# Ordering of the Pool-engine memsets that set up the mixer constants, with sel_bc packed into the upper partitions of the w_dt tensor

A Trainium2 kernel in raw Bass, reviewed for correctness before it was run.

## The reference

~~~python
import numpy as np
import jax
import jax.numpy as jnp
def _softmax(x, axis=-1):
    return jax.nn.softmax(x, axis=axis)
def _gelu(x):
    return jax.nn.gelu(x, approximate=True)
def _silu(x):
    return jax.nn.silu(x)
def _sigmoid(x):
    return jax.nn.sigmoid(x)
def _layernorm(x, axis=-1, eps=1e-05):
    m = jnp.mean(x, axis=axis, keepdims=True)
    v = jnp.var(x, axis=axis, keepdims=True)
    return (x - m) / jnp.sqrt(v + eps)
def _scatter_add(tgt, idx, src, axis=0):
    return tgt.at[idx].add(src)
def _segment_sum(src, seg, n):
    return jax.ops.segment_sum(src, seg, n)
kernel_name = 'mk_macaron_d1_jaxref_r4_614256'
def setup_inputs(seed: int=0):
    np.random.seed(seed)
    _w = jnp.asarray
    def _L0_attn_setup():
        import jax, jax.numpy as jnp
        import numpy as np
        D_MODEL = 256
        D_INNER = 512
        D_STATE = 16
        D_CONV = 4
        DT_RANK = 64
        EPS = 1e-05
        def _causal_depthwise_conv(x, conv_w, conv_b):
            B, L, C = x.shape
            xt = jnp.transpose(x, (0, 2, 1))
            xt = jnp.pad(xt, ((0, 0), (0, 0), (D_CONV - 1, 0)))
            k = conv_w[:, None, :]
            y = jax.lax.conv_general_dilated(xt, k, window_strides=(1,), padding='VALID', dimension_numbers=('NCH', 'OIH', 'NCH'), feature_group_count=C)
            y = y + conv_b[None, :, None]
            return jnp.transpose(y, (0, 2, 1))
        def _selective_scan(u, delta, A, Bm, Cm, D_param):
            dA = jnp.exp(delta[..., None] * A[None, None])
            dBu = delta[..., None] * Bm[:, :, None, :] * u[..., None]
            h0 = jnp.zeros((u.shape[0], u.shape[2], A.shape[1]), u.dtype)
            def step(h, inp):
                dA_t, dBu_t, c_t = inp
                h = dA_t * h + dBu_t
                y = jnp.einsum('bdn,bn->bd', h, c_t)
                return (h, y)
            xs = (jnp.moveaxis(dA, 1, 0), jnp.moveaxis(dBu, 1, 0), jnp.moveaxis(Cm, 1, 0))
            _, ys = jax.lax.scan(step, h0, xs)
            y = jnp.moveaxis(ys, 0, 1)
            return y + u * D_param[None, None]
        key = jax.random.key(seed)
        ks = jax.random.split(key, 10)
        B, L = (2, 256)
        w = lambda k, shape, s: jax.random.normal(k, shape, jnp.float32) * s
        A = jnp.tile(jnp.arange(1, D_STATE + 1, dtype=jnp.float32), (D_INNER, 1))
        return {'hidden_states': jax.random.normal(ks[0], (B, L, D_MODEL), jnp.float32), 'norm_w': jnp.ones((D_MODEL,), jnp.float32), 'norm_b': jnp.zeros((D_MODEL,), jnp.float32), 'in_proj_w': w(ks[1], (D_MODEL, 2 * D_INNER), 0.02), 'conv_w': w(ks[2], (D_INNER, D_CONV), 0.2), 'conv_b': jnp.zeros((D_INNER,), jnp.float32), 'x_proj_w': w(ks[3], (D_INNER, DT_RANK + 2 * D_STATE), 0.02), 'dt_proj_w': w(ks[4], (DT_RANK, D_INNER), 0.1), 'dt_proj_b': w(ks[5], (D_INNER,), 0.1), 'A_log': jnp.log(A), 'D_param': jnp.ones((D_INNER,), jnp.float32), 'out_proj_w': w(ks[6], (D_INNER, D_MODEL), 0.02)}
    _L0_attn_in = _L0_attn_setup()
    def _L0_ffn_setup():
        import jax, jax.numpy as jnp
        import numpy as np
        BLOCK = 16
        _GRID = jnp.array([0.0, 0.5, 1.0, 1.5, 2.0, 3.0, 4.0, 6.0], dtype=jnp.float32)
        _MID = jnp.array([0.25, 0.75, 1.25, 1.75, 2.5, 3.5, 5.0], dtype=jnp.float32)
        def fp4_quant_dequant(x):
            shape = x.shape
            xb = x.reshape(shape[:-1] + (shape[-1] // BLOCK, BLOCK))
            scale = jnp.max(jnp.abs(xb), axis=-1, keepdims=True) / 6.0
            scale = jnp.maximum(scale, jnp.float32(1e-12))
            xn = xb / scale
            idx = jnp.searchsorted(_MID, jnp.abs(xn))
            q = _GRID[idx] * jnp.sign(xn) * scale
            return q.reshape(shape)
        def fp4_linear(x, w):
            xq = fp4_quant_dequant(x)
            wq = fp4_quant_dequant(w)
            return jnp.einsum('bsk,nk->bsn', xq, wq)
        key = jax.random.key(seed)
        k1, k2, k3, k4 = jax.random.split(key, 4)
        H, I = (256, 704)
        x = jax.random.normal(k1, (4, 1024, H), dtype=jnp.float32)
        w_gate = jax.random.normal(k2, (I, H), dtype=jnp.float32) * 0.02
        w_up = jax.random.normal(k3, (I, H), dtype=jnp.float32) * 0.02
        w_down = jax.random.normal(k4, (H, I), dtype=jnp.float32) * 0.02
        return {'x': x, 'w_gate': w_gate, 'w_up': w_up, 'w_down': w_down}
    _L0_ffn_in = _L0_ffn_setup()
    _d = {'L0_attn_hidden_states': _L0_attn_in['hidden_states'], 'L0_attn_norm_w': _L0_attn_in['norm_w'], 'L0_attn_norm_b': _L0_attn_in['norm_b'], 'L0_attn_in_proj_w': _L0_attn_in['in_proj_w'], 'L0_attn_conv_w': _L0_attn_in['conv_w'], 'L0_attn_conv_b': _L0_attn_in['conv_b'], 'L0_attn_x_proj_w': _L0_attn_in['x_proj_w'], 'L0_attn_dt_proj_w': _L0_attn_in['dt_proj_w'], 'L0_attn_dt_proj_b': _L0_attn_in['dt_proj_b'], 'L0_attn_A_log': _L0_attn_in['A_log'], 'L0_attn_D_param': _L0_attn_in['D_param'], 'L0_attn_out_proj_w': _L0_attn_in['out_proj_w'], 'L0_ffn_w_gate': _L0_ffn_in['w_gate'], 'L0_ffn_w_up': _L0_ffn_in['w_up'], 'L0_ffn_w_down': _L0_ffn_in['w_down']}
    _x0 = _d['L0_attn_hidden_states']
    _d['L0_attn_hidden_states'] = jax.random.normal(jax.random.fold_in(jax.random.key(seed), 1), (8, 1024, 256), dtype=_x0.dtype)
    del _x0
    return _d
def reference(L0_attn_hidden_states, L0_attn_norm_w, L0_attn_norm_b, L0_attn_in_proj_w, L0_attn_conv_w, L0_attn_conv_b, L0_attn_x_proj_w, L0_attn_dt_proj_w, L0_attn_dt_proj_b, L0_attn_A_log, L0_attn_D_param, L0_attn_out_proj_w, L0_ffn_w_gate, L0_ffn_w_up, L0_ffn_w_down):
    def _L0_attn_ref(hidden_states, norm_w, norm_b, in_proj_w, conv_w, conv_b, x_proj_w, dt_proj_w, dt_proj_b, A_log, D_param, out_proj_w):
        import jax, jax.numpy as jnp
        import numpy as np
        D_MODEL = 256
        D_INNER = 512
        D_STATE = 16
        D_CONV = 4
        DT_RANK = 64
        EPS = 1e-05
        def _causal_depthwise_conv(x, conv_w, conv_b):
            B, L, C = x.shape
            xt = jnp.transpose(x, (0, 2, 1))
            xt = jnp.pad(xt, ((0, 0), (0, 0), (D_CONV - 1, 0)))
            k = conv_w[:, None, :]
            y = jax.lax.conv_general_dilated(xt, k, window_strides=(1,), padding='VALID', dimension_numbers=('NCH', 'OIH', 'NCH'), feature_group_count=C)
            y = y + conv_b[None, :, None]
            return jnp.transpose(y, (0, 2, 1))
        def _selective_scan(u, delta, A, Bm, Cm, D_param):
            dA = jnp.exp(delta[..., None] * A[None, None])
            dBu = delta[..., None] * Bm[:, :, None, :] * u[..., None]
            h0 = jnp.zeros((u.shape[0], u.shape[2], A.shape[1]), u.dtype)
            def step(h, inp):
                dA_t, dBu_t, c_t = inp
                h = dA_t * h + dBu_t
                y = jnp.einsum('bdn,bn->bd', h, c_t)
                return (h, y)
            xs = (jnp.moveaxis(dA, 1, 0), jnp.moveaxis(dBu, 1, 0), jnp.moveaxis(Cm, 1, 0))
            _, ys = jax.lax.scan(step, h0, xs)
            y = jnp.moveaxis(ys, 0, 1)
            return y + u * D_param[None, None]
        h = hidden_states
        mu = jnp.mean(h, axis=-1, keepdims=True)
        var = jnp.mean(jnp.square(h - mu), axis=-1, keepdims=True)
        h = (h - mu) * jax.lax.rsqrt(var + EPS) * norm_w + norm_b
        xz = h @ in_proj_w
        x, z = jnp.split(xz, 2, axis=-1)
        x = _causal_depthwise_conv(x, conv_w, conv_b)
        x = jax.nn.silu(x)
        A = -jnp.exp(A_log)
        xp = x @ x_proj_w
        dt_r = xp[..., :DT_RANK]
        Bm = xp[..., DT_RANK:DT_RANK + D_STATE]
        Cm = xp[..., DT_RANK + D_STATE:]
        delta = jax.nn.softplus(dt_r @ dt_proj_w + dt_proj_b)
        y = _selective_scan(x, delta, A, Bm, Cm, D_param)
        y = y * jax.nn.silu(z)
        return y @ out_proj_w
    def _L0_ffn_ref(x, w_gate, w_up, w_down):
        import jax, jax.numpy as jnp
        import numpy as np
        BLOCK = 16
        _GRID = jnp.array([0.0, 0.5, 1.0, 1.5, 2.0, 3.0, 4.0, 6.0], dtype=jnp.float32)
        _MID = jnp.array([0.25, 0.75, 1.25, 1.75, 2.5, 3.5, 5.0], dtype=jnp.float32)
        def fp4_quant_dequant(x):
            shape = x.shape
            xb = x.reshape(shape[:-1] + (shape[-1] // BLOCK, BLOCK))
            scale = jnp.max(jnp.abs(xb), axis=-1, keepdims=True) / 6.0
            scale = jnp.maximum(scale, jnp.float32(1e-12))
            xn = xb / scale
            idx = jnp.searchsorted(_MID, jnp.abs(xn))
            q = _GRID[idx] * jnp.sign(xn) * scale
            return q.reshape(shape)
        def fp4_linear(x, w):
            xq = fp4_quant_dequant(x)
            wq = fp4_quant_dequant(w)
            return jnp.einsum('bsk,nk->bsn', xq, wq)
        gate = fp4_linear(x, w_gate)
        y = fp4_linear(x, w_up)
        h = jax.nn.silu(gate) * y
        return fp4_linear(h, w_down)
    x = L0_attn_hidden_states
    x = x + 0.5 * _L0_ffn_ref(_layernorm(x, axis=-1), L0_ffn_w_gate, L0_ffn_w_up, L0_ffn_w_down)
    x = x + _L0_attn_ref(_layernorm(x, axis=-1), L0_attn_norm_w, L0_attn_norm_b, L0_attn_in_proj_w, L0_attn_conv_w, L0_attn_conv_b, L0_attn_x_proj_w, L0_attn_dt_proj_w, L0_attn_dt_proj_b, L0_attn_A_log, L0_attn_D_param, L0_attn_out_proj_w)
    x = x + 0.5 * _L0_ffn_ref(_layernorm(x, axis=-1), L0_ffn_w_gate, L0_ffn_w_up, L0_ffn_w_down)
    return x
_drawn_inputs = setup_inputs
def setup_inputs(seed=0):
    import zlib
    import numpy as np
    out = dict(_drawn_inputs(seed))
    spreads = {'L0_attn_norm_w': (1.0, 0.2),
     'L0_attn_norm_b': (0.0, 0.1),
     'L0_attn_conv_b': (0.0, 0.1),
     'L0_attn_D_param': (1.0, 0.2)}
    factors = {}
    for name, (base, spread) in spreads.items():
        noise = np.random.default_rng([zlib.crc32(name.encode()), seed]).standard_normal(out[name].shape)
        drawn = base * np.exp(spread * noise) if base else spread * noise
        out[name] = jnp.asarray(drawn.astype(out[name].dtype))
    for name, factor in factors.items():
        out[name] = (out[name] * factor).astype(out[name].dtype)
    return out
~~~

## The kernel before

This version failed with a data race:

~~~text
RaceCondition: Serialization hazard (Pool instruction with Q7 core 4 writing SBUF partitions 64-79 then Pool instruction with Q7 core 0 writing SBUF partitions 64-79): the earlier instruction is Pool instruction #12 and engine Pool is only synchronized with Pool instructions through #5 when the current instruction issues; two Q7 cores both reading, or both writing, the same 16 SBUF partitions at the same time can corrupt data and hang the Pool engine (seen on trn2 hardware). Make the Pool engine wait for the earlier instruction's completion before it issues the current one.
Earlier instruction:
I-1977 :  PL Memset out=[dt.float32@mix_zeros_set:[[12, 128], [1, 12]]] mode=Const constant=0 
Current instruction:
I-1978 :  PL Memset out=[dt.float32@mix_w_dt_and_sel_bc_set+32768:[[512, 64], [1, 256]]] mode=Const constant=0 
~~~

Parts that the change does not touch are left out, as marked.

~~~python
from contextlib import ExitStack
import concourse.bass as bass
from concourse import mybir
ALU = mybir.AluOpType
ACT = mybir.ActivationFunctionType
AX_X = mybir.AxisListType.X
F32 = mybir.dt.float32
BF16 = mybir.dt.bfloat16
P = 128
EPS = 1e-5
QBLOCK = 16
BELOW_ONE = 1.0 - 2.0**-23
KNEE = 2.0**22 * 77.0 / 64.0
ROOT = (0.17 * 2.0**22) ** 0.5
def span(eng, step, first, last, body, base):
    lo = body
    rounds = (last - body - lo) // body
    for i in range(first, lo):
        step(i, base + i)
    with eng.Fori(0, rounds) as it:
        for j in range(body):
            step(lo + j, it * body + (base + lo + j))
    for i in range(lo + rounds * body, last):
        step(i, base + i)
def blocks(ap):
    return ap.rearrange("p (n b) -> p n b", b=QBLOCK)
def spread(ap):
    return ap.unsqueeze(2).to_broadcast([ap.shape[0], ap.shape[1], QBLOCK])
class Alloc:
    def __init__(self, nc, ctx, prefix, at=None):
        self.nc, self.ctx, self.prefix, self.at = nc, ctx, prefix, at
    def sb(self, name, shape, dt=F32):
        if self.at is not None:
            size = 2 if dt == BF16 else 4
            for n in shape[1:]:
                size *= n
            t = self.nc.alloc_sbuf_tensor_at(self.prefix + name, shape, dt, offset=self.at)
            self.at += -(-size // 32) * 32
            return t
        return self.ctx.enter_context(self.nc.sbuf_tensor(self.prefix + name, shape, dt))
    def ps(self, name, shape, dt=F32):
        return self.ctx.enter_context(self.nc.psum_tensor(self.prefix + "ps_" + name, shape, dt))
    def sem(self, name):
        return self.nc.alloc_semaphore(name=self.prefix + name)
CHUNKS = 4
SLOTS = 16
NCH = 8
NST = 16
TAPS = 4
RANK = 64
QT = 256
RING = 8
class MixerConstants:
    def __init__(self, a, D, DI, XP):
        KD = D // P
        self.w_in = a.sb("w_in", [P, KD, 2 * DI])
        self.w_x = a.sb("w_x", [P, CHUNKS, XP])
        dt_sel = a.sb("w_dt_and_sel_bc", [P, DI])
        self.w_dt = dt_sel[0:RANK, :]
        self.sel_bc = dt_sel[RANK:P, 0:2 * P].rearrange("p (w n) -> p w n", w=2)
        self.w_out = a.sb("w_out", [P, CHUNKS, D])
        self.cw = a.sb("conv_w", [P, CHUNKS, TAPS])
        self.cb = a.sb("conv_b", [P, CHUNKS])
        self.dtb = a.sb("dt_b", [P, CHUNKS])
        self.dpar = a.sb("d_param", [P, CHUNKS])
        self.nw = a.sb("norm_w", [P, KD])
        self.nb = a.sb("norm_b", [P, KD])
        self.aneg = a.sb("a_neg", [P, DI // NCH])
        self.conv_diag = a.sb("conv_diag", [P, CHUNKS, TAPS, P])
        self.d_diag = a.sb("d_diag", [P, CHUNKS, P])
        self.sel = a.sb("sel", [P, 4, P], BF16)
        self.red = a.sb("red", [P, 4, 4, NCH])
        self.mhalf = a.sb("minus_half", [P, 2])
        self.one_eps = a.sb("one_and_eps", [P, 2])
        self.eps_sq = a.sb("eps_squared", [P, 2])
        self.minus = a.sb("minus_one", [P, 2])
        self.zeros = a.sb("zeros", [P, CHUNKS, TAPS - 1])
class Preparation:
    PARTS = ((0, 4), (4, 8), (8, 11))
    def __init__(self, nc, ctx, psum, ident, wgu, wd, wgu_out, wd_out, stored, const, weights, params, at):
        self.nc, self.psum, self.ident, self.const = nc, psum, ident, const
        self.wgu, self.wd, self.wgu_out, self.wd_out, self.stored = wgu, wd, wgu_out, wd_out, stored
        self.w_gate, self.w_up, self.w_down = weights
        self.params = params
        F, D = self.w_gate.shape
        self.F, self.D = F, D
        self.groups = 2 * F // P
        self.ND = D // P
        self.KD = -(-F // P)
        self.LASTK = F - (self.KD - 1) * P
        self.DI = params["conv_w"].shape[0]
        a = Alloc(nc, ctx, "prep_", at)
        widths = [(hi - lo) * D for lo, hi in self.PARTS] + [self.ND * F]
        self.raw = [a.sb(f"raw{w}", [P, n]) for w, n in enumerate(widths)]
        self.xn = [a.sb(f"scaled{w}", [P, n]) for w, n in enumerate(widths)]
        self.square = [a.sb(f"square{w}", [P, n], BF16) for w, n in enumerate(widths)]
        self.amax, self.scale, self.recip = ([a.sb(f"{name}{w}", [P, n // QBLOCK]) for w, n in enumerate(widths)]
                                             for name in ("amax", "scale", "recip"))
        self.alog = a.sb("a_log", [self.DI // NCH, P])
        self.alog_nd = a.sb("a_log_by_state", [self.DI // NCH, P])
        self.red8 = a.sb("red8", [P, NCH])
        self.end = a.at
        self.loaded = [a.sem(f"loaded{i}") for i in range(4)]
        self.dve_step = a.sem("dve_step")
        self.scales_done = a.sem("scales_done")
        self.divided = a.sem("divided")
        self.squared = a.sem("squared")
        self.quantised = a.sem("quantised")
        self.turned = a.sem("turned")
        self.kept = a.sem("kept")
        self.ident_zero = a.sem("ident_zero")
        self.ident_done = a.sem("ident_done")
        self.mixer_loaded = a.sem("mixer_loaded")
        self.const_step = a.sem("const_step")
        self.alog_turned = a.sem("alog_turned")
        self.alog_exp = a.sem("alog_exp")
        self.red8_done = a.sem("red8_done")
        self.alog_sorted = a.sem("alog_sorted")
        self.dve_steps = 0
        self.const_steps = 0
        self.mixer_loads = 16 * (6 + 3 * CHUNKS + 2 * (D // P))
    def rows(self, w, lo, hi):
        return w[lo:hi, :].rearrange("(s p) d -> p s d", p=min(P, hi - lo))
    def sync(self, sp, j):
        if j == -5:
            g = (self.F // P) * P
            half = self.F - g
            second = self.raw[1][:, :].rearrange("p (s d) -> p s d", d=self.D)
            sp.dma_start(second[:, 0:1, :], self.rows(self.w_gate, 512, g)).then_inc(self.loaded[1], 16)
            sp.dma_start(second[0:half, 1:2, :], self.rows(self.w_gate, g, self.F)).then_inc(self.loaded[1], 16)
            sp.dma_start(second[half:P, 1:2, :], self.rows(self.w_up, 0, P - half)).then_inc(self.loaded[1], 16)
            sp.dma_start(second[:, 2:4, :], self.rows(self.w_up, P - half, 3 * P - half)).then_inc(self.loaded[1], 16)
        if j == 0:
            const, p = self.const, self.params
            loads = [(const.w_in[:, :, :], p["in_proj_w"].rearrange("(k p) n -> p k n", p=P)),
                     (const.w_x[:, :, :], p["x_proj_w"].rearrange("(c p) n -> p c n", p=P)),
                     (const.w_dt[:, :], p["dt_proj_w"]),
                     (const.w_out[:, :, :], p["out_proj_w"].rearrange("(c p) n -> p c n", p=P)),
                     (const.cw[:, :, :], p["conv_w"].rearrange("(c p) j -> p c j", p=P)),
                     (self.alog[:, :], p["A_log"].rearrange("(g d) n -> g (d n)", d=NCH))]
            vectors = [(const.cb, p["conv_b"]), (const.dtb, p["dt_proj_b"]), (const.dpar, p["D_param"]),
                       (const.nw, p["norm_w"]), (const.nb, p["norm_b"])]
            for to, of in loads:
                sp.dma_start(to, of).then_inc(self.mixer_loaded, 16)
            for to, of in vectors:
                for k in range(to.shape[1]):
                    sp.dma_start(to[:, k:k + 1], of[k * P:(k + 1) * P].rearrange("(p a) -> p a", a=1))\
                      .then_inc(self.mixer_loaded, 16)
    def scalar_loads(self, act):
        half = P - (self.F - (self.F // P) * P)
        act.dma_start(self.raw[0][:, :].rearrange("p (s d) -> p s d", d=self.D), self.rows(self.w_gate, 0, 512))\
           .then_inc(self.loaded[0], 16)
        act.dma_start(self.raw[2][:, :].rearrange("p (s d) -> p s d", d=self.D),
                      self.rows(self.w_up, half + 2 * P, self.F)).then_inc(self.loaded[2], 16)
        act.dma_start(self.raw[3][:, :].rearrange("p (s f) -> p s f", s=self.ND),
                      self.w_down.rearrange("(s p) f -> p s f", p=P)).then_inc(self.loaded[3], 16)
    def dve_then(self, dve, ins):
        self.dve_steps += 1
        ins.then_inc(self.dve_step, 1)
        dve.wait_ge(self.dve_step, self.dve_steps)
    def block_scales(self, dve, w):
        V = self.nc.vector
        m, s, r = self.amax[w], self.scale[w], self.recip[w]
        dve.wait_ge(self.loaded[w], 64 if w == 1 else 16)
        self.dve_then(dve, V.tensor_reduce(m[:, :], blocks(self.raw[w][:, :]), AX_X, ALU.max,
                                           apply_absolute_value=True))
        self.dve_then(dve, V.tensor_scalar(s[:, :], m[:, :], 1.0 / 6.0, 1e-12, ALU.mult, ALU.max))
        self.dve_then(dve, V.reciprocal(r[:, :], s[:, :]))
        V.tensor_scalar(r[:, :], r[:, :], BELOW_ONE, None, ALU.mult).then_inc(self.scales_done, 1)
    def to_grid(self, dve, w):
        V = self.nc.vector
        xs, k = self.xn[w][:, :], self.square[w][:, :]
        dve.wait_ge(self.squared, w + 1)
        self.dve_then(dve, V.scalar_tensor_tensor(xs, k, KNEE, xs, ALU.add, ALU.add))
        self.dve_then(dve, V.scalar_tensor_tensor(xs, k, KNEE, xs, ALU.add, ALU.subtract, reverse1=True))
        V.tensor_tensor(blocks(self.raw[w][:, :]), blocks(xs), spread(self.scale[w][:, :]), ALU.mult)\
         .then_inc(self.quantised, 1)
    def vector(self, dve, j, point):
        at = (j, point)
        if at == (-3, 0):
            self.block_scales(dve, 0)
        elif at == (-2, 0):
            self.block_scales(dve, 1)
            self.block_scales(dve, 2)
            self.to_grid(dve, 0)
        elif at == (-1, 0):
            self.to_grid(dve, 1)
        elif at == (-1, 1):
            self.to_grid(dve, 2)
            self.block_scales(dve, 3)
        elif at == (0, 1):
            self.to_grid(dve, 3)
        elif at == (2, 0):
            dve.wait_ge(self.ident_done, 1)
            self.nc.vector.tensor_reduce(self.red8[:, :], self.ident[:, :].rearrange("p (n d) -> p d n", d=NCH),
                                         AX_X, ALU.add).then_inc(self.red8_done, 1)
    def pool_then(self, pool, ins):
        self.const_steps += 1
        ins.then_inc(self.const_step, 1)
        pool.wait_ge(self.const_step, self.const_steps)
    def divide(self, pool, w):
        pool.wait_ge(self.scales_done, w + 1)
        self.nc.gpsimd.tensor_tensor(blocks(self.xn[w][:, :]), blocks(self.raw[w][:, :]), spread(self.recip[w][:, :]),
                                     ALU.mult).then_inc(self.divided, 1)
    def gpsimd(self, pool, j):
        G, const, ident = self.nc.gpsimd, self.const, self.ident
        if j == -4:
            G.memset(ident[:, :], 0.0).then_inc(self.ident_zero, 1)
            pool.wait_ge(self.ident_zero, 1)
            G.affine_select(out=ident[:, :], in_=ident[:, :], compare_op=ALU.not_equal, fill=1.0,
                            base=0, pattern=[[-1, P]], channel_multiplier=1).then_inc(self.ident_done, 1)
            G.memset(const.mhalf[:, :], -0.5)
            G.memset(const.one_eps[:, :], 1.0 + EPS)
            G.memset(const.eps_sq[:, :], EPS * EPS)
            G.memset(const.minus[:, :], -1.0)
            G.memset(const.zeros[:, :, :], 0.0)
            G.memset(const.sel_bc[:, :, :], 0.0)
            G.memset(const.red[:, :, :, :], 0.0)
            self.pool_then(pool, G.memset(const.sel[:, :, :], 0.0))
        elif j == -3:
            self.divide(pool, 0)
        elif j == -2:
            self.divide(pool, 1)
            self.divide(pool, 2)
        elif j == 0:
            self.divide(pool, 3)
        elif 1 <= j <= 4:
            v = const.sel[:, j - 1, :].rearrange("p (n d) -> p n d", d=NCH)
            for s in range(3):
                self.pool_then(pool, G.affine_select(out=v, in_=v, compare_op=ALU.not_equal, fill=1.0,
                                                     base=-(32 * s + 8 * (j - 1)), pattern=[[0, NST], [-1, NCH]],
                                                     channel_multiplier=1))
        elif 5 <= j <= 6:
            v = const.sel_bc[:, j - 5, :].rearrange("p (n d) -> p n d", d=NCH)
            self.pool_then(pool, G.affine_select(out=v, in_=v, compare_op=ALU.not_equal, fill=1.0,
                                                 base=-(NST * (j - 5)), pattern=[[-1, NST], [0, NCH]],
                                                 channel_multiplier=1))
        elif j == 7:
            pool.wait_ge(self.red8_done, 1)
            for i in range(4):
                G.tensor_copy(const.red[:, i, i, :], self.red8[:, :])
    def bank_of(self, n):
        return (0, 5, 1, 2, 3, 7, 0, 5, 7)[n]
    def turn_part(self, pe, w):
        pe.wait_ge(self.quantised, w + 1)
        lo, hi = self.PARTS[w]
        for k in range(self.D // P):
            to = self.psum[:, self.bank_of(2 * w + k), :]
            for g in range(hi - lo):
                ins = self.nc.tensor.transpose(to[:, g * P:(g + 1) * P],
                                               self.raw[w][:, g * self.D + k * P:g * self.D + (k + 1) * P],
                                               self.ident[:, :])
            ins.then_inc(self.turned, 1)
    def tensor(self, pe, j, point):
        at = (j, point)
        if at == (-1, 0):
            pe.wait_ge(self.ident_done, 1)
            self.turn_part(pe, 0)
            self.turn_part(pe, 1)
        elif at == (0, 1):
            self.turn_part(pe, 2)
        elif at == (1, 0):
            pe.wait_ge(self.quantised, 4)
            pe.wait_ge(self.kept, 6)
            for n in range(3):
                to = self.psum[:, self.bank_of(6 + n), :]
                for i in range(2):
                    k = 2 * n + i
                    c = min(P, self.F - k * P)
                    for s in range(self.ND):
                        col = (i * self.ND + s) * P
                        ins = self.nc.tensor.transpose(to[0:c, col:col + P],
                                                       self.raw[3][:, s * self.F + k * P:s * self.F + k * P + c],
                                                       self.ident[:, :])
                ins.then_inc(self.turned, 1)
        elif at == (3, 0):
            pe.wait_ge(self.alog_sorted, 1)
            pe.wait_ge(self.kept, 9)
            n = self.DI // NCH
            self.nc.tensor.transpose(self.psum[:, 0, 0:n], self.alog_nd[:, :], self.ident[0:n, 0:n])\
                .then_inc(self.alog_turned, 1)
    def square_of(self, act, w):
        act.wait_ge(self.divided, w + 1)
        self.nc.scalar.activation(self.square[w][:, :], self.xn[w][:, :], ACT.Square, scale=ROOT)\
            .then_inc(self.squared, 1)
    def keep_part(self, act, w):
        lo, hi = self.PARTS[w]
        for k in range(self.D // P):
            n = 2 * w + k
            act.wait_ge(self.turned, n + 1)
            self.nc.scalar.activation(self.wgu[:, k, lo * P:hi * P], self.psum[:, self.bank_of(n), 0:(hi - lo) * P],
                                      ACT.Copy).then_inc(self.kept, 1)
    def scalar(self, act, j, point):
        at = (j, point)
        A, const = self.nc.scalar, self.const
        if at == (-3, 0):
            self.scalar_loads(act)
        elif at == (-2, 0):
            self.square_of(act, 0)
            self.square_of(act, 1)
        elif at == (-1, 0):
            self.keep_part(act, 0)
            self.square_of(act, 2)
        elif at == (-1, 1):
            self.keep_part(act, 1)
        elif at == (0, 0):
            self.keep_part(act, 2)
            act.wait_ge(self.kept, 6)
            act.dma_start(self.wgu_out, self.wgu[:, :, :]).then_inc(self.stored, 16)
        elif at == (0, 1):
            self.square_of(act, 3)
        elif at == (1, 0):
            two = self.ND * P
            for n in range(2):
                act.wait_ge(self.turned, 7 + n)
                A.activation(self.wd[:, 2 * n:2 * n + 2, :].rearrange("p k d -> p (k d)"),
                             self.psum[:, self.bank_of(6 + n), :], ACT.Copy).then_inc(self.kept, 1)
            act.wait_ge(self.turned, 9)
            last, L = self.bank_of(8), self.LASTK
            A.activation(self.wd[:, self.KD - 2, :], self.psum[:, last, 0:two], ACT.Copy)
            for half in range(2):
                ins = A.activation(self.wd[half * L:(half + 1) * L, self.KD - 1, :], self.psum[0:L, last, two:2 * two],
                                   ACT.Copy)
            ins.then_inc(self.kept, 1)
            act.wait_ge(self.kept, 9)
            act.dma_start(self.wd_out, self.wd[:, :, :]).then_inc(self.stored, 16)
        elif at == (2, 0):
            act.wait_ge(self.mixer_loaded, self.mixer_loads)
            A.activation(self.alog_nd[:, :].rearrange("g (n d) -> g n d", d=NCH),
                         self.alog[:, :].rearrange("g (d n) -> g n d", d=NCH), ACT.Copy).then_inc(self.alog_sorted, 1)
        elif at == (3, 1):
            act.wait_ge(self.alog_turned, 1)
            A.activation(const.aneg[:, :], self.psum[:, 0, 0:self.DI // NCH], ACT.Exp).then_inc(self.alog_exp, 1)
            act.wait_ge(self.alog_exp, 1)
            A.activation(const.aneg[:, :], const.aneg[:, :], ACT.Copy, scale=-1.0)
        elif point == 1 and 4 <= j < 4 + CHUNKS:
            c = j - 4
            act.wait_ge(self.ident_done, 1)
            A.activation(const.d_diag[:, c, :], self.ident[:, :], ACT.Copy, scale=const.dpar[:, c:c + 1])
            for t in range(TAPS):
                A.activation(const.conv_diag[:, c, t, :], self.ident[:, :], ACT.Copy, scale=const.cw[:, c, t:t + 1])
class FfnSignals:
    def __init__(self, a):
        self.x_loaded = [a.sem(f"x_loaded{r}") for r in range(8)]
        self.w_loaded = a.sem("w_loaded")
        self.weights_stored = a.sem("weights_stored")
        self.const_set = a.sem("const_set")
        self.stats_done = a.sem("stats_done")
        self.mv_done = a.sem("mv_done")
        self.var_eps = a.sem("var_eps")
        self.rstd_done = a.sem("rstd_done")
        self.mean_scaled = a.sem("mean_scaled")
        self.shift_done = a.sem("shift_done")
        self.xn_done = a.sem("xn_done")
        self.xm_done = a.sem("xm_done")
        self.xs_done = a.sem("xs_done")
        self.xrc_done = a.sem("xrc_done")
        self.xr_done = a.sem("xr_done")
        self.xt_done = a.sem("xt_done")
        self.xk_done = a.sem("xk_done")
        self.xmagic_done = a.sem("xmagic_done")
        self.xround_done = a.sem("xround_done")
        self.xq_done = a.sem("xq_done")
        self.x_turned = a.sem("x_turned")
        self.xT_kept = a.sem("xT_kept")
        self.gate_up_done = a.sem("gate_up_done")
        self.silu_done = a.sem("silu_done")
        self.h_done = a.sem("h_done")
        self.hm_done = a.sem("hm_done")
        self.hs_done = a.sem("hs_done")
        self.hrc_done = a.sem("hrc_done")
        self.hr_done = a.sem("hr_done")
        self.hn_done = a.sem("hn_done")
        self.hk_done = a.sem("hk_done")
        self.hmagic_done = a.sem("hmagic_done")
        self.hround_done = a.sem("hround_done")
        self.hq_done = a.sem("hq_done")
        self.h_turned = a.sem("h_turned")
        self.hT_kept = a.sem("hT_kept")
        self.down_done = a.sem("down_done")
        self.y_done = a.sem("y_done")
        self.y_stored = [a.sem(f"y_stored{r}") for r in range(4)]
        self.y_stats_done = a.sem("y_stats_done")
        self.y_mv_done = a.sem("y_mv_done")
        self.y_var_scaled = a.sem("y_var_scaled")
        self.y_var_done = a.sem("y_var_done")
        self.y_rstd_done = a.sem("y_rstd_done")
        self.y_mean_scaled = a.sem("y_mean_scaled")
        self.y_shift_done = a.sem("y_shift_done")
        self.yn_done = a.sem("yn_done")
        self.yn_stored = [a.sem(f"yn_stored{r}") for r in range(2)]
class Programs:
    def __init__(self, sync, vector, gpsimd, scalar, tensor):
        self.sync, self.vector, self.gpsimd, self.scalar, self.tensor = sync, vector, gpsimd, scalar, tensor
FIRST, REST = "first", "rest"
def bank(psum, first, count=1):
    return psum[:, first:first + count, :].rearrange("p a b -> p (a b)")
def ffn(nc, ctx, psum, call, sig, src, dst, ident, wgu, wd,
        at, late_at=None, prep=None, stored=None, wgu_in=None, wd_in=None, dst_normed=None, const=None, ahead=None):
    T, D = src.shape[0] // (2 * P), src.shape[1]
    F = wgu.shape[2] // 2
    NX, NH = D // QBLOCK, F // QBLOCK
    KX, KH = D // P, -(-F // P)
    LASTK = F - (KH - 1) * P
    base = call * T
    a = Alloc(nc, ctx, f"ffn{call + 1}_", at)
    x = a.sb("x", [P, 8, 2, D])
    stats = a.sb("stats", [P, 2, 6])
    mv = a.sb("mv", [P, 2, 2, 2])
    rstd = a.sb("rstd", [P, 2, 2])
    shift = a.sb("shift", [P, 2, 2])
    mhalf = a.sb("minus_half", [P, 2])
    minus = a.sb("minus_one", [P, 2])
    eps = a.sb("eps", [P, 2])
    xn = a.sb("xn", [P, 2, 2 * D])
    xt = a.sb("x_scaled", [P, 2 * D])
    xk = a.sb("x_square", [P, 2 * D], BF16)
    xm = a.sb("x_amax", [P, 2 * NX])
# ... lines 419 to 441 left out
    LATE = 0 if dst_normed is None else 2
# ... lines 443 to 446 left out
    LAST = (KH - 1) * P
    V = nc.vector
# ... lines 449 to 492 left out
    def vector(dve, part):
# ... lines 494 to 511 left out
        def step(j, i):
# ... lines 513 to 584 left out
            A = dst_normed is not None and on(j, i, -3)
# ... lines 586 to 608 left out
    def gpsimd(pool, part):
        G = nc.gpsimd
# ... lines 611 to 665 left out
    def scalar(act, part):
        A = nc.scalar
# ... lines 668 to 746 left out
    def tensor(pe, part):
        M = nc.tensor.matmul
# ... lines 749 to 836 left out
AHEAD, PLACES = 24, 5
FIRST_JOBS = [("T", 0), ("P", 0), ("P", 1), ("T", 1), ("C", 0), ("C", 1), ("C", 2), ("C", 3), ("P", 2), ("P", 3),
# ... lines 839 to 841 left out
FIRST_LOADS = {0: (0, 1), 5: (2,), 10: (3,)}
FIRST_SILU = {9: 0, 17: 1, 24: 2, 31: 3}
JOBS = [(0, "D", 2), (0, "D", 3), (1, "Z", 0), (2, "Z", 1), (4, "T", 0), (5, "P", 0), (6, "P", 1), (8, "O",
# ... lines 845 to 851 left out
PER_BATCH = {"T": 4, "P": 8, "C": 16, "X": 4, "B": 4, "D": 8, "Z": 8, "O": 4}
SILU_SLOTS = {13: 0, 26: 1, 37: 2, 45: 3}
LOAD_SLOTS = {0: (0, 1), 6: (2,), 15: (3,)}
LOG, ADD, SCALE = 2, 3, 4
CAST1, REST1, CAST2, CAST3 = 6, 7, 8, 9
SPREAD = 6
RES_SLOT = 50
SPREADS = 8
LATER = (0, 0, 0, 1)
STORE_SLOTS = {slot + 1: k for slot, kind, k in JOBS if kind == "O"}
GATE = 4
LAST_LOAD_SLOT = 48
LEAD = 2
QUAD = 6
EVERY, ASIDE_IN, ASIDE = 8, 6, 4
ASIDE_FROM = 104
# ... lines 868 to 888 left out
def mixer(nc, outer, psum, at, src, src_normed, dst, ident, B, const):
    N, D = src.shape
    L = N // B
    DI = CHUNKS * P
    XP = const.w_x.shape[2]
    KD = D // P
    SEL = 3 * 32
# ... lines 896 to 918 left out
    delta_dram = nc.dram_tensor("delta_rows", [2, DI, L], F32, kind="Internal").ap()
    du_dram = nc.dram_tensor("delta_u_rows", [2, CHUNKS, P - ASIDE_FROM, L], F32, kind="Internal").ap()
    S = a.sem
# ... lines 922 to 1022 left out
    def make(pe, r, R, kind, rel, n, bank):
# ... lines 1024 to 1051 left out
        elif kind == "B":
            which, h = divmod(n, 2)
            pe.wait_ge(taken["X"], b * 4 + 4)
            ins = nc.tensor.matmul(job, const.sel_bc[0:2 * NST, which, :],
                    xp[par][RANK:RANK + 2 * NST, h * 512:(h + 1) * 512], start=True, stop=True)
        elif kind == "D":
# ... lines 1058 to 1195 left out
    def run(block, after):
# ... lines 1197 to 1250 left out
        def _(pool):
            G = nc.gpsimd
# ... lines 1253 to 1280 left out
        def _(act):
            A = nc.scalar
# ... lines 1283 to 1328 left out
        def _(dve):
            V = nc.vector
# ... lines 1331 to 1371 left out
        def _(pe):
            M = nc.tensor.matmul
            def sum_quad(r, R, m, h):
# ... lines 1375 to 1380 left out
                for q in range(4):
                    ins = M(y[32 * q:32 * q + 32, :], const.red[:, i, :, :].rearrange("p a b -> p (a b)"),
                            w[:, (4 * m + q) % RING, h * 512:(h + 1) * 512],
                            start=(i == 0), stop=False, skip_group_check=True)
# ... lines 1385 to 1431 left out
def macaron_kernel(nc, hidden, norm_w, norm_b, in_proj_w, conv_w, conv_b, x_proj_w, dt_proj_w, dt_proj_b,
                   A_log, D_param, out_proj_w, w_gate, w_up, w_down, out):
    B, L, D = hidden.shape
    F = w_gate.shape[0]
    tokens = hidden.rearrange("b l d -> (b l) d")
    result = out.rearrange("b l d -> (b l) d")
    after_ffn1 = nc.dram_tensor("after_ffn1", [B * L, D], F32, kind="Internal").ap()
    normed = nc.dram_tensor("normed_ffn1", [B * L, D], F32, kind="Internal").ap()
    after_mixer = nc.dram_tensor("after_mixer", [B * L, D], F32, kind="Internal").ap()
    with ExitStack() as ctx:
# ... lines 1442 to 1446 left out
        wgu_fp4 = nc.dram_tensor("w_gate_up_fp4", shapes[0], F32, kind="Internal").ap()
        wd_fp4 = nc.dram_tensor("w_down_fp4", shapes[1], F32, kind="Internal").ap()
# ... lines 1449 to 1491 left out
_INS = ["L0_attn_hidden_states", "L0_attn_norm_w", "L0_attn_norm_b", "L0_attn_in_proj_w", "L0_attn_conv_w",
        "L0_attn_conv_b", "L0_attn_x_proj_w", "L0_attn_dt_proj_w", "L0_attn_dt_proj_b", "L0_attn_A_log",
        "L0_attn_D_param", "L0_attn_out_proj_w", "L0_ffn_w_gate", "L0_ffn_w_up", "L0_ffn_w_down"]
def kernel(**inputs):
# ... lines 1496 to 1502 left out
    for name in _INS:
        a = _np.ascontiguousarray(inputs[name])
        arrays[f"in_{name}_dram"] = a
        args.append(nc.dram_tensor(f"in_{name}_dram", a.shape, _mybir.dt.from_np(a.dtype), kind="ExternalInput").ap())
    shape = inputs["L0_attn_hidden_states"].shape
    args.append(nc.dram_tensor("out_0_dram", shape, _mybir.dt.float32, kind="ExternalOutput").ap())
# ... lines 1509 to 1512 left out
~~~

## The change

The mixer keeps `w_dt` in partitions 0-63 and the selector `sel_bc` in partitions 64-127 of one SBUF tensor, so some Pool instructions start at partition 64. The change clears `red` first and makes Pool wait for it. It then clears `sel_bc` behind its own wait and clears `sel` last. The half-height memset is thereby fenced from the full-height Pool work on both sides.

~~~diff
--- before.py
+++ after.py
@@ -213,10 +213,10 @@
             G.memset(const.one_eps[:, :], 1.0 + EPS)
             G.memset(const.eps_sq[:, :], EPS * EPS)
             G.memset(const.minus[:, :], -1.0)
             G.memset(const.zeros[:, :, :], 0.0)
-            G.memset(const.sel_bc[:, :, :], 0.0)
-            G.memset(const.red[:, :, :, :], 0.0)
+            self.pool_then(pool, G.memset(const.red[:, :, :, :], 0.0))
+            self.pool_then(pool, G.memset(const.sel_bc[:, :, :], 0.0))
             self.pool_then(pool, G.memset(const.sel[:, :, :], 0.0))
         elif j == -3:
             self.divide(pool, 0)
         elif j == -2:
~~~

## The check

The check is the build for the chip, then a run in the instruction-level simulator with its race detector on. The run must end, and the outputs must be finite and agree with the reference within bounds. The ways it can end:

A. it passes
B. a data race: two accesses to the same memory (SBUF, PSUM or DRAM) that nothing orders, a PSUM bank conflict among them
C. a semaphore race: a wait that different increments can meet, or an increment or clear that is not ordered with a wait and can change what the wait sees
D. deadlock or hang: instructions wait on each other for ever, whether the build finds the cycle, the simulator stops, or the run times out
E. NaN or inf turns up in an output or on the way
F. wrong values: finite, but they differ from the reference by more than the check allows
G. a read of memory that was never written or still holds another tile's data, or an access out of bounds
H. the build refuses the kernel: no space, an operand or instruction that the hardware rules do not allow, or a check of the builder such as low-precision accumulation
I. the chip stops the program with an error

## The review, before the run

**The rule at stake.** The detector assigns Q7 cores by an instruction's start partition. A full-height Pool instruction reaches partitions 64-79 through core 4. An instruction on `sel_bc`, which starts at partition 64, reaches them through core 0. The Trainium skill's page "GPSIMD Engine Reference" says that consecutive Pool instructions are not a barrier between cores and that a wait on the producer's semaphore is needed. Every Pool instruction on `sel_bc` therefore needs a wait covering all earlier full-height Pool work, and another wait before the next full-height one.

**The edited block, j == -4.**
- `pool_then(red memset)` increments `const_step` to 1 and Pool waits for 1. Each core takes its instructions in order, so the wait also covers `zeros`, `minus`, `eps_sq` and the rest. This closes the reported pair.
- The `sel_bc` memset raises the count to 2 and Pool waits for 2, so the full-height `sel` memset that follows is safe.
- The `sel` memset raises it to 3 and Pool waits for 3. `divide(pool, 0)` then starts with the memsets of this block complete.

**Semaphore counts.** `const_steps` is a Python counter, and the preparation's matches end at j = 7, which appears to lie in the static prologue of `span`. After -4 the count is 3. Steps 1-4 add 12 and steps 5-6 add 2. Each wait asks for exactly the increment just attached, on the same engine, and a memset waits on no other engine. No deadlock or ambiguous wait appears.

**The other Pool instructions that start at partition 64.** These are in `elif 5 <= j <= 6`: `v = const.sel_bc[:, j - 5, :]` followed by `self.pool_then(pool, G.affine_select(out=v, in_=v, ...))`. `pool_then` waits only after its instruction, so nothing in this branch waits before it.
- At j = 4 the last `sel` affine_select is fenced, but the FFN pipeline is running by then. Its own `gpsimd` step probably issues full-height products, such as the h scaling, on the model of `divide`.
- Those carry increments for other engines (`hn_done`). A wait on DVE in a later step may cover older ones through buffer reuse.
- The product issued just before the affine_select would still be open. It does not matter whether the preparation call sits at the head or tail of the step.
- The pair would be core 4 writing partitions 64-79 for the FFN product, then core 0 writing 64-79 for `sel_bc`. That is the class of hazard already reported. Step 6 repeats it after step 5's FFN work.
- It is safe if the hidden FFN Pool code waits on its own last instruction, or if the preparation call comes right after such a wait. No visible line does this.

**Checked and found safe.**
- At steps 1-4, affine_select on `sel` is full height, so each core keeps its own partitions.
- At step 7, the copies into `red` are full height, follow the fenced step 6, and the `red` memset completed long before.
- The `w_dt` DMA writes partitions 0-63 and `sel_bc` occupies 64-127, so the bytes do not overlap.
- The memset covers all 256 columns of `sel_bc`, and the matmul reads rows 0-31 of it, so nothing there is uninitialised.
- The `B` matmul takes `sel_bc[0:2 * NST]` and `xp[RANK:RANK + 2 * NST]`, both at partitions 64-95, so the row groups agree.
- In affine_select, channel p equals 16w + n at the filled places. This gives rows 0-15 for B and 16-31 for C, if channels count from the operand's first row.
- Swapping `red` and `sel_bc` changes no value. The arithmetic is untouched.

**Least trusted place.** The affine_select on `sel_bc` at j = 5, issued behind unfenced full-height FFN work on Pool. The edit fences the memset but not this second use of the same partitions.

Chances: A 0.28, B 0.61, C 0.01, D 0.02, E 0.01, F 0.04, G 0.01, H 0.02, I 0.00.

Forecast: B

## The result

The version failed with a data race.

~~~text
RaceCondition: Serialization hazard (Pool instruction with Q7 core 4 reading SBUF partitions 64-79 then Pool instruction with Q7 core 0 reading SBUF partitions 64-79): the earlier instruction is Pool instruction #90 and engine Pool is only synchronized with Pool instructions through #89 when the current instruction issues; two Q7 cores both reading, or both writing, the same 16 SBUF partitions at the same time can corrupt data and hang the Pool engine (seen on trn2 hardware). Make the Pool engine wait for the earlier instruction's completion before it issues the current one.
Earlier instruction:
I-2166 :  PL TensorTensor wait:S[ffn_y_mean_scaled]>=2 out=[dt.float32@ffn1_y_shift_128_set:[[2, 128], [1, 2]]] in=[dt.float32@ffn1_y_shift_128_set:[[2, 128], [1, 2]], dt.float32@mix_minus_one_set:[[2, 128], [1, 2]]] op=AluOpType.mult  update:S[ffn_y_shift_done]++1
Current instruction:
I-2167 :  PL TensorScalarAffineSelect out=[dt.float32@mix_w_dt_and_sel_bc_set+32768:[[512, 64], [1, 128]]] in=[R[Pool_val_1065353216_2168], dt.float32@mix_w_dt_and_sel_bc_set+32768:[[512, 64], [1, 128]]] base=0 pattern=[[-1, 16], [0, 8]] channel_multiplier=1 compare_op=AluOpType.not_equal fill_value=nan  update:S[prep_const_step]++1
~~~

## The repair

A later version passed the same check. Against the failing version:

~~~diff
--- before.py
+++ after.py
@@ -51,19 +51,19 @@
 QT = 256
 RING = 8
 class MixerConstants:
     def __init__(self, a, D, DI, XP):
         KD = D // P
         self.w_in = a.sb("w_in", [P, KD, 2 * DI])
         self.w_x = a.sb("w_x", [P, CHUNKS, XP])
         dt_sel = a.sb("w_dt_and_sel_bc", [P, DI])
         self.w_dt = dt_sel[0:RANK, :]
-        self.sel_bc = dt_sel[RANK:P, 0:2 * P].rearrange("p (w n) -> p w n", w=2)
+        self.sel_bc = dt_sel[:, 0:2 * P].rearrange("p (w n) -> p w n", w=2)
         self.w_out = a.sb("w_out", [P, CHUNKS, D])
         self.cw = a.sb("conv_w", [P, CHUNKS, TAPS])
         self.cb = a.sb("conv_b", [P, CHUNKS])
         self.dtb = a.sb("dt_b", [P, CHUNKS])
         self.dpar = a.sb("d_param", [P, CHUNKS])
         self.nw = a.sb("norm_w", [P, KD])
         self.nb = a.sb("norm_b", [P, KD])
         self.aneg = a.sb("a_neg", [P, DI // NCH])
         self.conv_diag = a.sb("conv_diag", [P, CHUNKS, TAPS, P])
@@ -134,18 +134,19 @@
             const, p = self.const, self.params
             loads = [(const.w_in[:, :, :], p["in_proj_w"].rearrange("(k p) n -> p k n", p=P)),
                      (const.w_x[:, :, :], p["x_proj_w"].rearrange("(c p) n -> p c n", p=P)),
                      (const.w_dt[:, :], p["dt_proj_w"]),
                      (const.w_out[:, :, :], p["out_proj_w"].rearrange("(c p) n -> p c n", p=P)),
                      (const.cw[:, :, :], p["conv_w"].rearrange("(c p) j -> p c j", p=P)),
                      (self.alog[:, :], p["A_log"].rearrange("(g d) n -> g (d n)", d=NCH))]
             vectors = [(const.cb, p["conv_b"]), (const.dtb, p["dt_proj_b"]), (const.dpar, p["D_param"]),
                        (const.nw, p["norm_w"]), (const.nb, p["norm_b"])]
+            sp.wait_ge(self.const_step, 1)
             for to, of in loads:
                 sp.dma_start(to, of).then_inc(self.mixer_loaded, 16)
             for to, of in vectors:
                 for k in range(to.shape[1]):
                     sp.dma_start(to[:, k:k + 1], of[k * P:(k + 1) * P].rearrange("(p a) -> p a", a=1))\
                       .then_inc(self.mixer_loaded, 16)
     def scalar_loads(self, act):
         half = P - (self.F - (self.F // P) * P)
         act.dma_start(self.raw[0][:, :].rearrange("p (s d) -> p s d", d=self.D), self.rows(self.w_gate, 0, 512))\
@@ -208,38 +209,40 @@
             G.memset(ident[:, :], 0.0).then_inc(self.ident_zero, 1)
             pool.wait_ge(self.ident_zero, 1)
             G.affine_select(out=ident[:, :], in_=ident[:, :], compare_op=ALU.not_equal, fill=1.0,
                             base=0, pattern=[[-1, P]], channel_multiplier=1).then_inc(self.ident_done, 1)
             G.memset(const.mhalf[:, :], -0.5)
             G.memset(const.one_eps[:, :], 1.0 + EPS)
             G.memset(const.eps_sq[:, :], EPS * EPS)
             G.memset(const.minus[:, :], -1.0)
             G.memset(const.zeros[:, :, :], 0.0)
-            self.pool_then(pool, G.memset(const.red[:, :, :, :], 0.0))
-            self.pool_then(pool, G.memset(const.sel_bc[:, :, :], 0.0))
+            G.memset(const.sel_bc[:, :, :], 0.0)
+            G.memset(const.red[:, :, :, :], 0.0)
             self.pool_then(pool, G.memset(const.sel[:, :, :], 0.0))
         elif j == -3:
             self.divide(pool, 0)
         elif j == -2:
             self.divide(pool, 1)
             self.divide(pool, 2)
         elif j == 0:
             self.divide(pool, 3)
         elif 1 <= j <= 4:
             v = const.sel[:, j - 1, :].rearrange("p (n d) -> p n d", d=NCH)
             for s in range(3):
                 self.pool_then(pool, G.affine_select(out=v, in_=v, compare_op=ALU.not_equal, fill=1.0,
                                                      base=-(32 * s + 8 * (j - 1)), pattern=[[0, NST], [-1, NCH]],
                                                      channel_multiplier=1))
         elif 5 <= j <= 6:
+            if j == 5:
+                pool.wait_ge(self.mixer_loaded, self.mixer_loads)
             v = const.sel_bc[:, j - 5, :].rearrange("p (n d) -> p n d", d=NCH)
             self.pool_then(pool, G.affine_select(out=v, in_=v, compare_op=ALU.not_equal, fill=1.0,
-                                                 base=-(NST * (j - 5)), pattern=[[-1, NST], [0, NCH]],
+                                                 base=-(RANK + NST * (j - 5)), pattern=[[-1, NST], [0, NCH]],
                                                  channel_multiplier=1))
         elif j == 7:
             pool.wait_ge(self.red8_done, 1)
             for i in range(4):
                 G.tensor_copy(const.red[:, i, i, :], self.red8[:, :])
     def bank_of(self, n):
         return (0, 5, 1, 2, 3, 7, 0, 5, 7)[n]
     def turn_part(self, pe, w):
         pe.wait_ge(self.quantised, w + 1)
@@ -1046,19 +1049,19 @@
                         start=(t == 0), stop=(t == TAPS - 1))
         elif kind == "X":
             pe.wait_ge(silu_u, b * 4 + (n + 1))
             for c in range(CHUNKS):
                 ins = nc.tensor.matmul(job[0:XP, 0:QT], const.w_x[:, c, :], u[par][:, c, n * QT:(n + 1) * QT],
                         start=(c == 0), stop=(c == CHUNKS - 1))
         elif kind == "B":
             which, h = divmod(n, 2)
             pe.wait_ge(taken["X"], b * 4 + 4)
-            ins = nc.tensor.matmul(job, const.sel_bc[0:2 * NST, which, :],
+            ins = nc.tensor.matmul(job, const.sel_bc[RANK:RANK + 2 * NST, which, :],
                     xp[par][RANK:RANK + 2 * NST, h * 512:(h + 1) * 512], start=True, stop=True)
         elif kind == "D":
             c, h = divmod(n, 2)
             pe.wait_ge(taken["X"], b * 4 + 4)
             ins = nc.tensor.matmul(job, const.w_dt[:, c * P:(c + 1) * P], xp[par][0:RANK, h * 512:(h + 1) * 512],
                     start=True, stop=True)
         elif kind == "Z":
             c, h = divmod(n, 2)
             pe.wait_ge(taken["T"], b * 4 + 4)
~~~

## Which parts matter

Each of these was run through the same check:

- the repair without its part at lines 234 to 236 (from `v = const.sel_bc[:, j - 5, :].rearrange("p (n d) -> p n d", d=NCH)`) of the failing version: passed the check
- only the part of the repair at lines 60 to 60 (from `self.sel_bc = dt_sel[RANK:P, 0:2 * P].rearrange("p (w n) -> p w n", w=`) of the failing version: was refused by the build ("AssertionError: matmul: rhs (identity, for transpose()) starts at SBUF partition 64 and lhsT (in_, for transpose()) at 0; the moving and stationary operands must start at the same partition (the compiler back end fails NEFF generation with "Matmult's Fmap and Weight must start at the same partition index in SB"); slice rhs from the partitions lhsT occupies /   line 24, in span: step(i, base + i) /   line 816, in step: ahead.pe(pe, k)")
- only the part of the repair at lines 217 to 218 (from `self.pool_then(pool, G.memset(const.red[:, :, :, :], 0.0))`) of the failing version: failed with a data race ("RaceCondition: Serialization hazard (Pool instruction with Q7 core 4 writing SBUF partitions 64-79 then Pool instruction with Q7 core 0 writing SBUF partitions 64-79): the earlier instruction is Pool instruction #12 and engine Pool is only synchronized with Pool instructions through #5 when the current instruction issues; two Q7 cores both reading, or both writing, the same 16 SBUF partitions at the same time can corrupt data and hang the Pool engine (seen on trn2 hardware). Make the Pool engine wait for the earlier instruction's completion before it iss")
- only the part of the repair at lines 1055 to 1055 (from `ins = nc.tensor.matmul(job, const.sel_bc[0:2 * NST, which, :],`) of the failing version: was refused by the build ("IndexError: slice (Some(64), Some(96), None) for dimension 0 is out of range [0, 64] for [64, 2, 128] /   line 24, in span: step(i, base + i) /   line 816, in step: ahead.pe(pe, k)")
- the repair without its part at lines 60 to 60 (from `self.sel_bc = dt_sel[RANK:P, 0:2 * P].rearrange("p (w n) -> p w n", w=`) of the failing version: was refused by the build ("IndexError: slice (Some(64), Some(96), None) for dimension 0 is out of range [0, 64] for [64, 2, 128] /   line 24, in span: step(i, base + i) /   line 819, in step: ahead.pe(pe, k)")
- the repair without its part at lines 143 to 143 (from `for to, of in loads:`) of the failing version: failed with a data race ("RaceCondition: Single-core race (core 0) / WRITE(mix_w_dt_and_sel_bc) without proper synchronization with prior op WRITE(mix_w_dt_and_sel_bc) which is Pool instruction #13, but this WRITE is only synchronized with Pool instructions through #4. The current op is SDMA packets on HWDGE queue of SP (qSPDynamicHW) engines 0,1,2,3,4,5,6,7,8,9,10,11,12,13,14,15 (#12 on engine 0). / Prior Instruction I-1978 :  PL Memset out=[dt.float32@mix_w_dt_and_sel_bc_set:[[512, 128], [1, 256]]] mode=Const constant=0 ")

## Why

**The fault.** `self.sel_bc = dt_sel[RANK:P, 0:2 * P]` makes every Pool instruction on `sel_bc` start at partition 64. By the tool's message, such an instruction serves partitions 64-79 with Q7 core 0, while a 128-row instruction serves them with core 4. Pool must therefore wait for the last 128-row instruction before each one on `sel_bc`.

The edit puts that wait before the `sel_bc` memset only. The branch `elif 5 <= j <= 6:` issues `G.affine_select(out=v, in_=v, ...)` on `sel_bc` through `pool_then`, which waits after its instruction and never before it.

**The message.** I-2167 is the select of step 5: `base=0` matches `-(NST * (j - 5))` only for j = 5. The instruction before it, I-2166, is the FFN's 128-row multiply on `y_shift`, Pool #90. Its completion raises `ffn_y_shift_done`, and Pool is synchronised only through #89. Both instructions have operands reaching partitions 64-79, through cores 4 and 0. Their tensors differ, so the hazard is two cores using the same partitions and not shared bytes. The earlier memset pair is no longer reported, so the edit did close that pair.

**What cures it.** Line 60 widens `sel_bc` to all 128 rows. Its memset and selects then start at partition 0 like the other 128-row Pool work, and each core keeps its own partitions. That removes the hazard itself; it does not merely silence the check. The other parts follow from the wider view.

- Line 1055 takes `sel_bc[RANK:RANK + 2 * NST, which, :]`, so both matmul operands start at partition 64. Line 60 alone is refused for unequal start partitions. Line 1055 without line 60 is refused with an IndexError. The two go together.
- The memset now also writes rows 0-63, where `w_dt` is loaded. `sp.wait_ge(self.const_step, 1)` at line 143 orders the load after it. Without that wait the run failed with a race between the DMA and I-1978.
- Lines 217-218 alone only bring back the old failure, so they do not cure anything. In the full repair they do matter by reading: the first `const_step` increment now comes from the `sel` memset, after the `sel_bc` memset. With the failing order it would come from the `red` memset, before it, and SP's wait for 1 would be too early. The repair without these lines was not run.
- Lines 234-236 hold the wait on `mixer_loaded` and the new base. The repair without them passed, so they have no part in curing the race.

**What that pass does not show.** With the old base on the wide view, the condition p = 16w + n puts the ones in rows 0-31, which belong to `w_dt`. Rows 64-95, which the `B` matmul reads, stay zero. The new base, `-(RANK + NST * (j - 5))`, puts them at rows 64-95 and leaves `w_dt` as it was. By reading, the version without this part loses the scan's contribution, yet it passed. The likely explanation is that the output bounds do not notice that loss, but no run measures it. The detector also found no race without the `mixer_loaded` wait, so some other chain seems to order the load before the select. ACT waits on `mixer_loaded` at step (2, 0); the rest of such a chain is not printed.

**Smaller repair, not run.** Keep the 64-row view and make Pool wait, before each of the two selects, for the completion of its own latest 128-row instruction, for step 5 through `ffn_y_shift_done`. Whether step 6 would also have failed is not shown.

## On a chip

The tool's message says that two Q7 cores both reading, or both writing, the same 16 partitions at once can corrupt data and hang the Pool engine, and that this was seen on trn2 hardware, so harm on a chip is possible when the two instructions overlap. The Trainium skill's "GPSIMD Engine Reference" supports the missing order between cores across consecutive Pool instructions, but the case it measures is a stale read after another core's write; for this read-read pair the claim rests on the message alone.

## The review in hindsight

The review named the cause, the line and the letter. The deciding step was to list every other Pool instruction that starts at partition 64 and to note that `pool_then` "waits only after its instruction, so nothing in this branch waits before it". It then reasoned that a later wait on DVE might cover older FFN products while "the product issued just before the affine_select would still be open". The message bears out the second part: synchronised through #89, with #90 open. The wait that covers #89 is the one printed on I-2166, `wait:S[ffn_y_mean_scaled]>=2`.

Two details need a note. It expected "core 4 writing partitions 64-79 for the FFN product", with the h scaling as an example; the reported pair is core 4 reading and core 0 reading, and the instruction is the small `y_shift` multiply. Both instructions also write partitions 64-79, so by reading the write pair exists as well, though the message does not report it. The sentence "It does not matter whether the preparation call sits at the head or tail of the step" had no visible line behind it.

## What to carry to other kernels

When a Pool instruction starts at a partition other than 0, list every Pool instruction on that tensor and look for a wait before each one that covers the latest full-height Pool instruction, and for another after it before the next full-height one; a helper that waits only afterwards fences one side. Fencing the reported pair may only move the failure to the next use of the same slice. Widening the view so that it starts at partition 0 removed the hazard here but made its writes cover its neighbour's rows, so check the order of the loads into those rows, and check whether offsets and matmul slices must move as well. A passing run of a partial repair does not prove its values right where the code shows them misplaced.
